# Feed-forward hidden-layer matmuls: rotating over three PSUM banks in the tail of the schedule once the attention scores are finished

A Trainium2 kernel in raw Bass, reviewed for correctness before it was run.

## The reference

~~~python
import numpy as np
import jax
import jax.numpy as jnp
def _softmax(x, axis=-1):
    return jax.nn.softmax(x, axis=axis)
def _gelu(x):
    return jax.nn.gelu(x, approximate=True)
def _silu(x):
    return jax.nn.silu(x)
def _sigmoid(x):
    return jax.nn.sigmoid(x)
def _layernorm(x, axis=-1, eps=1e-05):
    m = jnp.mean(x, axis=axis, keepdims=True)
    v = jnp.var(x, axis=axis, keepdims=True)
    return (x - m) / jnp.sqrt(v + eps)
def _scatter_add(tgt, idx, src, axis=0):
    return tgt.at[idx].add(src)
def _segment_sum(src, seg, n):
    return jax.ops.segment_sum(src, seg, n)
kernel_name = 'mk_seq_postln_d1_jaxref_r8_a02440'
def setup_inputs(seed: int=0):
    np.random.seed(seed)
    _w = jnp.asarray
    def _L0_attn_setup():
        import jax, jax.numpy as jnp
        import numpy as np
        import math
        D_MODEL = 128
        NUM_HEADS = 16
        D_HEAD = D_MODEL // NUM_HEADS
        N_FREQ = D_HEAD // 2 + 1
        COMPRESSION_RATIO = 0.5
        def _spectral_filter(t, mask):
            tf = jnp.fft.rfft(t, axis=-1)
            tf = tf * mask
            return jnp.fft.irfft(tf, n=t.shape[-1], axis=-1).astype(t.dtype)
        key = jax.random.key(seed)
        k_x, k_qkv, k_out, k_b, k_m = jax.random.split(key, 5)
        B, S = (2, 256)
        x = jax.random.normal(k_x, (B, S, D_MODEL), dtype=jnp.float32)
        w_qkv = jax.random.normal(k_qkv, (D_MODEL, 3 * D_MODEL), dtype=jnp.float32) / math.sqrt(D_MODEL)
        w_out = jax.random.normal(k_out, (D_MODEL, D_MODEL), dtype=jnp.float32) / math.sqrt(D_MODEL)
        b_out = jax.random.normal(k_b, (D_MODEL,), dtype=jnp.float32) * 0.01
        init_logit = math.log(COMPRESSION_RATIO / (1.0 - COMPRESSION_RATIO))
        mask_logits = init_logit + 0.1 * jax.random.normal(k_m, (N_FREQ,), dtype=jnp.float32)
        return {'x': x, 'w_qkv': w_qkv, 'w_out': w_out, 'b_out': b_out, 'mask_logits': mask_logits}
    _L0_attn_in = _L0_attn_setup()
    def _L0_ffn_setup():
        import jax, jax.numpy as jnp
        import numpy as np
        B, S, D, F, E = (2, 256, 128, 512, 8)
        LN_EPS = 1e-05
        def _layer_norm(x, gamma, beta):
            mu = jnp.mean(x, axis=-1, keepdims=True)
            var = jnp.mean(jnp.square(x - mu), axis=-1, keepdims=True)
            return (x - mu) * jax.lax.rsqrt(var + LN_EPS) * gamma + beta
        key = jax.random.key(seed)
        ks = jax.random.split(key, 8)
        def xavier(k, shape):
            fan_in, fan_out = (shape[-1], shape[-2])
            a = jnp.sqrt(6.0 / (fan_in + fan_out))
            return jax.random.uniform(k, shape, jnp.float32, -a, a)
        return {'tgt': jax.random.normal(ks[0], (B, S, D), jnp.float32), 'Wr': xavier(ks[1], (E, D)), 'br': jnp.zeros((E,), jnp.float32), 'W1': xavier(ks[2], (E, F, D)), 'b1': jnp.zeros((E, F), jnp.float32), 'W2': xavier(ks[3], (E, D, F)), 'b2': jnp.zeros((E, D), jnp.float32), 'gamma': jnp.ones((D,), jnp.float32), 'beta': jnp.zeros((D,), jnp.float32)}
    _L0_ffn_in = _L0_ffn_setup()
    _d = {'L0_attn_x': _L0_attn_in['x'], 'L0_attn_w_qkv': _L0_attn_in['w_qkv'], 'L0_attn_w_out': _L0_attn_in['w_out'], 'L0_attn_b_out': _L0_attn_in['b_out'], 'L0_attn_mask_logits': _L0_attn_in['mask_logits'], 'L0_ffn_Wr': _L0_ffn_in['Wr'], 'L0_ffn_br': _L0_ffn_in['br'], 'L0_ffn_W1': _L0_ffn_in['W1'], 'L0_ffn_b1': _L0_ffn_in['b1'], 'L0_ffn_W2': _L0_ffn_in['W2'], 'L0_ffn_b2': _L0_ffn_in['b2'], 'L0_ffn_gamma': _L0_ffn_in['gamma'], 'L0_ffn_beta': _L0_ffn_in['beta']}
    _x0 = _d['L0_attn_x']
    _d['L0_attn_x'] = jax.random.normal(jax.random.fold_in(jax.random.key(seed), 1), (8, 512, 128), dtype=_x0.dtype)
    del _x0
    return _d
def reference(L0_attn_x, L0_attn_w_qkv, L0_attn_w_out, L0_attn_b_out, L0_attn_mask_logits, L0_ffn_Wr, L0_ffn_br, L0_ffn_W1, L0_ffn_b1, L0_ffn_W2, L0_ffn_b2, L0_ffn_gamma, L0_ffn_beta):
    def _L0_attn_ref(x, w_qkv, w_out, b_out, mask_logits):
        import jax, jax.numpy as jnp
        import numpy as np
        import math
        D_MODEL = 128
        NUM_HEADS = 16
        D_HEAD = D_MODEL // NUM_HEADS
        N_FREQ = D_HEAD // 2 + 1
        COMPRESSION_RATIO = 0.5
        def _spectral_filter(t, mask):
            tf = jnp.fft.rfft(t, axis=-1)
            tf = tf * mask
            return jnp.fft.irfft(tf, n=t.shape[-1], axis=-1).astype(t.dtype)
        B, S, D = x.shape
        H, dh = (NUM_HEADS, D_HEAD)
        qkv = x @ w_qkv
        q, k, v = jnp.split(qkv, 3, axis=-1)
        to_heads = lambda t: t.reshape(B, S, H, dh).transpose(0, 2, 1, 3)
        q, k, v = (to_heads(q), to_heads(k), to_heads(v))
        mask = jax.nn.sigmoid(mask_logits)
        q = _spectral_filter(q, mask)
        k = _spectral_filter(k, mask)
        scores = jnp.einsum('bhqd,bhkd->bhqk', q, k) / math.sqrt(dh)
        attn = jax.nn.softmax(scores, axis=-1)
        out = jnp.einsum('bhqk,bhkd->bhqd', attn, v)
        out = out.transpose(0, 2, 1, 3).reshape(B, S, D)
        return out @ w_out + b_out
    def _L0_ffn_ref(tgt, Wr, br, W1, b1, W2, b2, gamma, beta):
        import jax, jax.numpy as jnp
        import numpy as np
        B, S, D, F, E = (2, 256, 128, 512, 8)
        LN_EPS = 1e-05
        def _layer_norm(x, gamma, beta):
            mu = jnp.mean(x, axis=-1, keepdims=True)
            var = jnp.mean(jnp.square(x - mu), axis=-1, keepdims=True)
            return (x - mu) * jax.lax.rsqrt(var + LN_EPS) * gamma + beta
        logits = jnp.einsum('bsd,ed->bse', tgt, Wr) + br
        top_v, top_i = jax.lax.top_k(logits, 2)
        top_w = jax.nn.softmax(top_v, axis=-1)
        n_exp = logits.shape[-1]
        router_w = jnp.sum(jax.nn.one_hot(top_i, n_exp, dtype=top_w.dtype) * top_w[..., None], axis=-2)
        h = jnp.einsum('bsd,efd->bsef', tgt, W1) + b1
        h = jax.nn.relu(h)
        o = jnp.einsum('bsef,edf->bsed', h, W2) + b2
        tgt2 = jnp.einsum('bsed,bse->bsd', o, router_w)
        return _layer_norm(tgt + tgt2, gamma, beta)
    x = L0_attn_x
    x = _layernorm(x + _L0_attn_ref(x, L0_attn_w_qkv, L0_attn_w_out, L0_attn_b_out, L0_attn_mask_logits), axis=-1)
    x = _layernorm(x + _L0_ffn_ref(x, L0_ffn_Wr, L0_ffn_br, L0_ffn_W1, L0_ffn_b1, L0_ffn_W2, L0_ffn_b2, L0_ffn_gamma, L0_ffn_beta), axis=-1)
    return x
_drawn_inputs = setup_inputs
def setup_inputs(seed=0):
    import zlib
    import numpy as np
    out = dict(_drawn_inputs(seed))
    spreads = {'L0_ffn_br': (0.0, 0.1),
     'L0_ffn_b1': (0.0, 0.1),
     'L0_ffn_b2': (0.0, 0.1),
     'L0_ffn_gamma': (1.0, 0.2),
     'L0_ffn_beta': (0.0, 0.1)}
    factors = {'L0_attn_b_out': 3.32, 'L0_attn_mask_logits': 23.25}
    for name, (base, spread) in spreads.items():
        noise = np.random.default_rng([zlib.crc32(name.encode()), seed]).standard_normal(out[name].shape)
        drawn = base * np.exp(spread * noise) if base else spread * noise
        out[name] = jnp.asarray(drawn.astype(out[name].dtype))
    for name, factor in factors.items():
        out[name] = (out[name] * factor).astype(out[name].dtype)
    return out
~~~

## The kernel before

This version passed the check below.

~~~python
from contextlib import ExitStack
import numpy as np
import concourse.bass as bass
from concourse import mybir
from concourse.alu_op_type import AluOpType as ALU
ACT = mybir.ActivationFunctionType
F32 = mybir.dt.float32
F32R = mybir.dt.float32r
I32 = mybir.dt.int32
X = mybir.AxisListType.X
NB = 8
S = 512
D = 128
H = 16
E = 8
SCALE = 1.0 / np.sqrt(8.0)
EPS = 1e-5
MAGIC = 0x5F3759DF
HS = 32
T_XIN = -16
T_Q, T_K = -12, -9
T_HALF = 7
T_V = 24
T_MX = 33
T_ST = 39
T_XR = 60
T_CHAIN = T_ST + 37
T_H = T_CHAIN + 12
WARM = {T_ST - 2: 8, T_ST + 1: 4}
LAG = 3
T_FIN = T_H + LAG + 33
class Counter:
    def __init__(self, sem):
        self.sem, self.n = sem, 0
    def mark(self, instruction):
        self.n += 1
        instruction.then_inc(self.sem, 1)
        return (self.sem, self.n)
class Dmas:
    def __init__(self, sem):
        self.sem, self.n = sem, 0
    def mark(self, instruction):
        self.n += 16
        instruction.then_inc(self.sem, 16)
        return (self.sem, self.n)
def build_program(nc, x, xT, wqkvT, wv, w_out, b_out, mlog, wrT, br, w1T, b1T, w2T, b2T, gamma, beta,
                  basis, ident_c, desc_c, out):
    with ExitStack() as ctx:
        def sb(name, shape, dt=F32):
            return ctx.enter_context(nc.sbuf_tensor(name, shape, dt))
        def psum(name):
            return ctx.enter_context(nc.psum_tensor(name, [128, 512], F32))
        def sem(name):
            return ctx.enter_context(nc.semaphore(name))
        pe, act, dve, pool, sp = nc.tensor, nc.scalar, nc.vector, nc.gpsimd, nc.sync
        cp, ca, cv, cg = (Counter(sem(n)) for n in ("c_pe", "c_act", "c_dve", "c_pool"))
        d_w = [Dmas(sem(f"d_w{i}")) for i in range(8)]
        d_x, d_xr, d_qw, d_q0, d_q1, d_mw, d_mr, d_o, d_ww, d_out = (
            [Dmas(sem(f"d_{n}{i}")) for i in range(2)]
            for n in ("x", "xr", "qw", "q0", "q1", "mw", "mr", "o", "ww", "out"))
        d_wb = [Dmas(sem(f"d_wb{i}")) for i in range(3)]
        seen = {}
        def need(engine, token):
            key = (id(engine), id(token[0]))
            if seen.get(key, 0) < token[1]:
                engine.wait_ge(token[0], token[1])
                seen[key] = token[1]
        psS = [psum(f"psS{i}") for i in range(2)]
        psT = [psum(f"psT{i}") for i in range(2)]
        psO, psH, psY, psM = psum("psO"), psum("psH"), psum("psY"), psum("psM")
        ident = sb("ident", [128, 128])
        desc = sb("desc", [128, 32])
        w1h, w1l, w2h, w2l = (sb(n, [128, 4096], F32R) for n in ("w1h", "w1l", "w2h", "w2l"))
        QK = [sb(f"QK{i}", [128, 2, 2048], F32R) for i in range(2)]
        P = sb("P", [128, 8, 512])
        hF = sb("hF", [128, 3, 512])
        hH = sb("hH", [128, 5, 512], F32R)
        hL = sb("hL", [128, 5, 512], F32R)
        Oe = sb("Oe", [128, 2, 512])
        Oc, Dc, On = (sb(n, [128, 512]) for n in ("Oc", "Dc", "On"))
        V = [sb(f"V{i}", [128, 4, 16, 16]) for i in range(2)]
        xTs = [sb(f"xTs{i}", [128, 512]) for i in range(2)]
        xr, R, fin = (sb(n, [128, 4, 128]) for n in ("xr", "R", "fin"))
        F = R
        qh = sb("qh", [128, 512], F32R)
        ql = sb("ql", [128, 512], F32R)
        mx = [sb(f"mx{i}", [128, 4, 16]) for i in range(2)]
        mh = sb("mh", [16, 2, 512], F32R)
        x1 = [sb(f"x1{i}", [128, 4, 128]) for i in range(2)]
        x1T = On
        x1h = [sb(f"x1h{i}", [128, 512], F32R) for i in range(2)]
        x1l = [sb(f"x1l{i}", [128, 512], F32R) for i in range(2)]
        accT = [sb(f"accT{i}", [128, 512]) for i in range(2)]
        tt = sb("tt", [128, 512])
        Wb = [sb(f"Wb{i}", [128, 512]) for i in range(3)]
        wTs = sb("wTs", [8, 512])
        wrs = sb("wrs", [128, 8])
        wqk_t, cm = Oc[:, 0:256], Oc[:, 256:384]
        wqk = sb("wqk", [128, 2, 128])
        wvs = sb("wvs", [128, 128])
        wos = sb("wos", [128, 128])
        bs = Oe[:].rearrange("p a b -> p (a b)")
        ml = sb("ml", [128, 8])
        b1s = sb("b1s", [128, 32])
        b2s = sb("b2s", [128, 8])
        bo, ga, be = (sb(n, [128, 128]) for n in ("bo", "ga", "be"))
        brs = sb("brs", [128, 8])
        lg, e1, t1, oh1, l2, oh2 = (sb(n, [128, 4, 8]) for n in ("lg", "e1", "t1", "oh1", "l2", "oh2"))
        rm = sb("rm", [128, 8, 4])
        wt = sb("wt", [128, 4, 8])
        stat = [sb(f"stat{i}", [128, 4, 6]) for i in range(3)]
        mvs = [sb(f"mvs{i}", [128, 4, 2]) for i in range(3)]
        sml = [sb(f"sml{i}", [128, 3, 4]) for i in range(3)]
        qk_dram = [nc.dram_tensor(f"qk_dram{i}", (4, 4, 8, 2048), F32, kind="Internal").ap() for i in range(2)]
        m_dram = [nc.dram_tensor(f"m_dram{i}", (16, 2, 512), F32, kind="Internal").ap() for i in range(2)]
        w_dram = [nc.dram_tensor(f"w_dram{i}", (8, 512), F32, kind="Internal").ap() for i in range(2)]
        xr_v = x.rearrange("b (t p) d -> b p t d", p=128)
        out_v = out.rearrange("b (t p) d -> b p t d", p=128)
        def rows(ap_row, n=128):
            return ap_row.partition_broadcast(n)
        T = {}
        def load(i, dst, src):
            T["w", i] = d_w[i].mark(sp.dma_start(dst, src))
        load(0, bs[:, 0:640], basis)
        load(0, wqk_t, wqkvT)
        load(0, ml[:, 0:5], rows(mlog))
        T["x", 0] = d_x[0].mark(sp.dma_start(xTs[0][:], xT[:, 0:512]))
        load(1, ident[:], ident_c)
        load(1, wvs[:], wv)
        load(3, P[:].rearrange("p a b -> p (a b)"), w1T)
        load(2, wos[:], w_out)
        load(2, bo[:], rows(b_out))
        load(5, wrs[:], wrT)
        load(5, brs[:], rows(br))
        load(5, b1s[:], b1T)
        load(5, b2s[:], b2T)
        load(5, ga[:], rows(gamma))
        load(5, be[:], rows(beta))
        load(5, desc[:], desc_c)
        for i in range(2):
            T["qk1", i] = cg.mark(pool.memset(QK[i][:, 1, :].bitcast(F32), 1.0))
        for i in range(2):
            T["v1", i] = cg.mark(pool.memset(V[i][:], 1.0))
        zero = cv.mark(dve.memset(R[:], 0.0))
        need(pe, zero)
        T["o0"] = cp.mark(pe.matmul(psO[:], R[:, 0, :], R[:].rearrange("p t d -> p (t d)"), start=True, stop=True))
        need(act, T["w", 0])
        T["sig"] = ca.mark(act.activation(ml[:, 0:5], ml[:, 0:5], ACT.Exp, scale=-1.0))
        need(dve, T["sig"])
        a = cv.mark(dve.tensor_scalar(ml[:, 0:5], ml[:, 0:5], 1.0, None, ALU.add))
        need(dve, a)
        a = cv.mark(dve.reciprocal(ml[:, 0:5], ml[:, 0:5]))
        need(dve, a)
        need(dve, T["w", 0])
        a = cv.mark(dve.tensor_scalar(cm, bs[:, 0:128], ml[:, 0:1], None, ALU.mult))
        for f in range(1, 5):
            need(dve, a)
            a = cv.mark(dve.scalar_tensor_tensor(out=cm, in0=bs[:, 128 * f:128 * f + 128], scalar=ml[:, f:f + 1],
                                                 in1=cm, op0=ALU.mult, op1=ALU.add))
        T["cm"] = a
        need(pe, T["cm"])
        for i in range(2):
            mm = pe.matmul(psM[:, 128 * i:128 * i + 128], wqk_t[:, 128 * i:128 * i + 128], cm, start=True, stop=True)
        T["fold"] = cp.mark(mm)
        need(act, T["fold"])
        ca.mark(act.mul(wqk[:, 0, :], psM[:, 0:128], float(SCALE)))
        T["wqk"] = ca.mark(act.copy(wqk[:, 1, :], psM[:, 128:256]))
        T["M"] = T["wqk"]
        def split(name, hi, lo):
            for i in range(8):
                c = slice(512 * i, 512 * i + 512)
                need(act, T["w", name])
                a = ca.mark(act.copy(hi[:, c], P[:, i, :]))
                need(pool, a)
                T["split", name] = cg.mark(pool.tensor_tensor(lo[:, c], P[:, i, :], hi[:, c], ALU.subtract))
        def split_weights():
            split(3, w1h, w1l)
            need(sp, T["split", 3])
            load(4, P[:].rearrange("p a b -> p (a b)"), w2T)
            split(4, w2h, w2l)
        def x_in(b):
            if b >= 2:
                need(sp, T["v_pe", b - 2])
            if b > 0:
                T["x", b] = d_x[b % 2].mark(sp.dma_start(xTs[b % 2][:], xT[:, 512 * b:512 * b + 512]))
        def residual_in(b):
            if b >= 1:
                need(sp, T["r1", b - 1])
            T["xr", b] = d_xr[b % 2].mark(sp.dma_start(xr[:], xr_v[b]))
            need(pool, T["xr", b])
            need(pool, T["w", 2])
            T["xb", b] = cg.mark(pool.tensor_tensor(xr[:], xr[:], bo[:].unsqueeze(1).to_broadcast([128, 4, 128]),
                                                    ALU.add))
        def m_take():
            while "M" not in T:
                yield 1
            token = T.pop("M")
            yield 1
            need(pe, token)
        def project(b, w):
            yield from m_take()
            need(pe, T["x", b])
            need(pe, T["wqk"])
            T["q_pe", b, w] = cp.mark(pe.matmul(psM[:], wqk[:, w, :], xTs[b % 2][:], start=True, stop=True))
            yield 1
            need(dve, T["q_pe", b, w])
            if "qw" in T:
                need(dve, T["qw"])
            T["q_h"] = cv.mark(dve.tensor_copy(qh[:], psM[:]))
            yield 1
            need(dve, T["q_h"])
            T["q_l", b, w] = cv.mark(dve.tensor_tensor(ql[:], psM[:], qh[:], ALU.subtract))
            T["M"] = T["q_l", b, w]
            need(sp, T["q_l", b, w])
            if b >= 2:
                need(sp, T["q1", b - 2])
            for plane, s in ((1 + w, qh), (3 * w, ql)):
                T["qw"] = d_qw[b % 2].mark(sp.dma_start(
                    qk_dram[b % 2][plane].rearrange("j d (g q) -> (j d g) q", g=4), s[:].bitcast(F32)))
            T["qw", b] = T["qw"]
            if w == 1:
                spread(b, 0)
        def spread(b, half):
            tile, dr, d = QK[b % 2], qk_dram[b % 2], (d_q0, d_q1)[half][b % 2]
            need(sp, T["qw", b])
            need(sp, T["qk1", b % 2])
            if b >= 2:
                need(sp, T["st_pe", b - 2, 8 * half + 7])
            c = slice(1024 * half, 1024 * half + 1024)
            for j in range(4):
                for r, planes in ((0, slice(1, 3)), (8, slice(1, 4, 2)), (16, slice(0, 3, 2))):
                    p = 32 * j + r
                    T["q%d" % half, b] = d.mark(sp.dma_start(
                        tile[p:p + 8, :, c].bitcast(F32), dr[planes, j, :, c].rearrange("w d q -> d w q")))
        def values(b):
            i = b % 2
            yield from m_take()
            need(pe, T["w", 1])
            for t in range(4):
                mm = pe.matmul(psM[:, 128 * t:128 * t + 128], xTs[i][:, 128 * t:128 * t + 128], wvs[:],
                               start=True, stop=True)
            T["v_pe", b] = cp.mark(mm)
            yield 2
            need(act, T["v_pe", b])
            need(act, T["v1", i])
            if b >= 2:
                need(act, T["pv_pe", b - 2, 3])
            T["v", b] = ca.mark(act.copy(V[i][:, :, :, 0:8], psM[:].rearrange("p (t h d) -> p t h d", t=4, h=16)))
            T["M"] = T["v", b]
        def s_pair(b, slot, p):
            g, t = divmod(slot, 4)
            tile = QK[b % 2]
            need(pe, T["q%d" % (g // 2), b])
            for j in (2 * p, 2 * p + 1):
                k = j % 2
                if ("smax", k) in T:
                    need(pe, T["smax", k])
                q0 = 512 * g + 128 * t
                T["s_pe", k] = cp.mark(pe.matmul(psS[k][:], tile[32 * j:32 * j + 24, 0, q0:q0 + 128],
                                                 tile[32 * j:32 * j + 24, 1, 512 * g:512 * g + 512],
                                                 start=True, stop=True))
        def row_max(b, slot, p, k):
            g, t = divmod(slot, 4)
            need(dve, T["s_pe", k])
            if b >= 2 and slot == 0:
                need(dve, T["mx_pe", b - 2])
            c = 4 * (2 * p + k) + g
            T["smax", k] = cv.mark(dve.tensor_reduce(mx[b % 2][:, t, c:c + 1], psS[k][:], X, ALU.max))
            T["max", b] = T["smax", k]
        def maxima(b):
            i = b % 2
            yield from m_take()
            need(pe, T["max", b])
            need(pe, T["w", 1])
            for t in range(4):
                mm = pe.transpose(psM[0:16, 128 * t:128 * t + 128], mx[i][:, t, :], ident[:])
            T["mx_pe", b] = cp.mark(mm)
            yield 1
            need(dve, T["mx_pe", b])
            if b > 0:
                need(dve, T["mw", b - 1])
            a = cv.mark(dve.tensor_scalar(mh[:, 0, :], psM[0:16, :], -1.0, None, ALU.mult))
            yield 1
            need(dve, a)
            T["mh", b] = cv.mark(dve.scalar_tensor_tensor(out=mh[:, 1, :], in0=psM[0:16, :], scalar=-1.0,
                                                          in1=mh[:, 0, :], op0=ALU.mult, op1=ALU.subtract))
            T["M"] = T["mh", b]
            need(sp, T["mh", b])
            if b >= 2:
                need(sp, T["mr", b - 2])
            T["mw", b] = d_mw[i].mark(sp.dma_start(m_dram[i], mh[:].bitcast(F32)))
            need(sp, T["mw", b])
            md = m_dram[i].rearrange("(j g) n q -> n j g q", g=4)
            for n in range(2):
                T["mr", b] = d_mr[i].mark(sp.dma_start(
                    QK[i][24 + n:128:32, 0, :].rearrange("p (g q) -> p g q", g=4).bitcast(F32), md[n]))
        def st_pair(b, slot, p):
            g, kt = divmod(slot, 4)
            tile = QK[b % 2]
            need(pe, T["mr", b])
            for j in (2 * p, 2 * p + 1):
                k = j % 2
                if ("exp", k) in T:
                    need(pe, T["exp", k])
                k0 = 512 * g + 128 * kt
                T["t_pe", k] = cp.mark(pe.matmul(psT[k][:], tile[32 * j:32 * j + 26, 1, k0:k0 + 128],
                                                 tile[32 * j:32 * j + 26, 0, 512 * g:512 * g + 512],
                                                 start=True, stop=True))
            T["st_pe", b, slot] = T["t_pe", 1]
        def exp_pair(b, slot, p):
            for j in (2 * p, 2 * p + 1):
                k = j % 2
                need(act, T["t_pe", k])
                ring = (slot * 4 + j) % 8
                need(act, T["pring", ring] if ("pring", ring) in T else T["split", 4])
                T["exp", k] = ca.mark(act.activation(P[:, ring, :], psT[k][:], ACT.Exp))
                T["p", b, slot, j] = (T["exp", k], ring)
        def weighted(b, slot):
            g, kt = divmod(slot, 4)
            need(pe, T["v", b])
            if kt == 0 and "oe" in T:
                need(pe, T["oe"])
            for j in range(4):
                tok, ring = T["p", b, slot, j]
                need(pe, tok)
                mm = pe.matmul(psO[32 * j:32 * j + 16, :], V[b % 2][:, kt, 4 * g + j, :], P[:, ring, :],
                               start=kt == 0, stop=kt == 3)
            tok = cp.mark(mm)
            for j in range(4):
                T["pring", T["p", b, slot, j][1]] = tok
            if kt == 3:
                T["pv_pe", b, g] = tok
                need(act, tok)
                if ("og", g % 2) in T:
                    need(act, T["og", g % 2])
                T["oe"] = ca.mark(act.copy(Oe[:, g % 2, :], psO[:]))
                need(sp, T["oe"])
                if b > 0 and g == 0:
                    need(sp, T["norm", b - 1])
                for j in range(4):
                    r = 32 * g + 8 * j
                    d_o[g % 2].mark(sp.dma_start(Oc[r:r + 8, :], Oe[32 * j:32 * j + 8, g % 2, :]))
                    T["og", g % 2] = d_o[g % 2].mark(sp.dma_start(Dc[r:r + 8, :], Oe[32 * j + 8:32 * j + 16, g % 2, :]))
        def rstd(n, mv):
            ve, rs, nt = sml[n][:, 0, :], sml[n][:, 1, :], sml[n][:, 2, :]
            def do(ins):
                a = cv.mark(ins)
                return a
            a = do(dve.tensor_scalar(ve, mv[:, :, 1], EPS, None, ALU.add))
            yield 1
            need(dve, a)
            a = do(dve.tensor_scalar(rs.bitcast(I32), ve.bitcast(I32), 1, None, ALU.logical_shift_right))
            yield 1
            need(dve, a)
            a = do(dve.tensor_scalar(rs.bitcast(I32), rs.bitcast(I32), -1, MAGIC, ALU.mult, ALU.add))
            for _ in range(3):
                yield 1
                need(dve, a)
                a = do(dve.tensor_tensor(nt, rs, rs, ALU.mult))
                yield 1
                need(dve, a)
                a = do(dve.scalar_tensor_tensor(out=nt, in0=nt, scalar=-0.5, in1=ve, op0=ALU.mult, op1=ALU.mult))
                yield 1
                need(dve, a)
                a = do(dve.scalar_tensor_tensor(out=rs, in0=nt, scalar=1.5, in1=rs, op0=ALU.add, op1=ALU.mult))
            T["rs", n] = a
        def layer_norm(n, engine, counter, dst, src, ready, free):
            st, mv = stat[n], mvs[n]
            need(dve, ready)
            if ("ln", n) in T:
                need(dve, T["ln", n])
            for t in range(4):
                a = cv.mark(dve.bn_stats(st[:, t, :], src[:, t, :]))
            yield 1
            need(dve, a)
            for t in range(4):
                a = cv.mark(dve.bn_aggr(mv[:, t, :], st[:, t, :]))
            yield 1
            need(dve, a)
            yield from rstd(n, mv)
            yield 1
            need(engine, T["rs", n])
            for tok in free:
                need(engine, tok)
            for t in range(4):
                a = counter.mark(engine.tensor_scalar(dst[:, t, :], src[:, t, :], mv[:, t, 0:1],
                                                      sml[n][:, 1, t:t + 1], ALU.subtract, ALU.mult))
            T["ln", n] = a
        def over(ap):
            return ap.unsqueeze(2).to_broadcast([128, 4, 8])
        def chain(b):
            i = b % 2
            need(dve, T["og", 0])
            need(dve, T["og", 1])
            a = cv.mark(dve.reciprocal(Dc[:], Dc[:]))
            yield 2
            need(dve, a)
            if b > 0:
                need(dve, T["log_pe", b - 1])
            T["norm", b] = cv.mark(dve.tensor_tensor(On[:], Oc[:], Dc[:], ALU.mult))
            yield 3
            yield from m_take()
            need(pe, T["norm", b])
            need(pe, T["w", 2])
            for t in range(4):
                mm = pe.matmul(psM[:, 128 * t:128 * t + 128], On[:, 128 * t:128 * t + 128], wos[:],
                               start=True, stop=True)
            T["out_pe", b] = cp.mark(mm)
            yield 2
            need(dve, T["out_pe", b])
            need(dve, T["xb", b])
            if ("ln", 1) in T:
                need(dve, T["ln", 1])
            T["r1", b] = cv.mark(dve.tensor_tensor(R[:], psM[:].rearrange("p (t d) -> p t d", t=4), xr[:], ALU.add))
            T["M"] = T["r1", b]
            yield 1
            yield from layer_norm(0, dve, cv, x1[i], R, T["r1", b], [T["x1_last", b - 2]] if b >= 2 else [])
            T["x1", b] = T["ln", 0]
            yield 2
            yield from m_take()
            need(pe, T["x1", b])
            for t in range(4):
                mm = pe.transpose(psM[:, 128 * t:128 * t + 128], x1[i][:, t, :], ident[:])
            T["x1_pe", b] = cp.mark(mm)
            yield 1
            need(dve, T["x1_pe", b])
            if b >= 2:
                need(dve, T["h_pe", b - 2])
            a = cv.mark(dve.tensor_copy(x1h[i][:], psM[:]))
            yield 1
            need(dve, a)
            T["x1l", b] = cv.mark(dve.tensor_tensor(x1l[i][:], psM[:], x1h[i][:], ALU.subtract))
            yield 1
            T["x1T", b] = cv.mark(dve.tensor_copy(x1T[:], psM[:]))
            T["M"] = T["x1T", b]
            yield 2
            yield from m_take()
            need(pe, T["x1T", b])
            need(pe, T["w", 5])
            for t in range(4):
                mm = pe.matmul(psM[:, 8 * t:8 * t + 8], x1T[:, 128 * t:128 * t + 128], wrs[:], start=True, stop=True)
            T["log_pe", b] = cp.mark(mm)
            yield 1
            need(dve, T["log_pe", b])
            need(dve, T["w", 5])
            dsc = desc[:].rearrange("p (t e) -> p t e", t=4)
            a = cv.mark(dve.tensor_tensor(lg[:], psM[:, 0:32].rearrange("p (t e) -> p t e", t=4),
                                          brs[:].unsqueeze(1).to_broadcast([128, 4, 8]), ALU.add))
            T["M"] = a
            for n, (l, oh) in enumerate(((lg, oh1), (l2, oh2))):
                yield 1
                need(dve, a)
                a = cv.mark(dve.tensor_reduce(rm[:, 2 * n, :], l[:], X, ALU.max))
                need(dve, a)
                a = cv.mark(dve.tensor_tensor(e1[:], l[:], over(rm[:, 2 * n, :]), ALU.is_ge))
                yield 1
                need(dve, a)
                a = cv.mark(dve.tensor_tensor(t1[:], e1[:], dsc, ALU.mult))
                need(dve, a)
                a = cv.mark(dve.tensor_reduce(rm[:, 2 * n + 1, :], t1[:], X, ALU.max))
                yield 1
                need(dve, a)
                a = cv.mark(dve.tensor_tensor(oh[:], t1[:], over(rm[:, 2 * n + 1, :]), ALU.is_equal))
                if n == 0:
                    need(dve, a)
                    a = cv.mark(dve.scalar_tensor_tensor(out=l2[:], in0=oh1[:], scalar=-3e38, in1=lg[:],
                                                         op0=ALU.mult, op1=ALU.add))
            T["gap"] = cv.mark(dve.tensor_tensor(rm[:, 4, :], rm[:, 2, :], rm[:, 0, :], ALU.subtract))
            yield 1
            need(act, T["gap"])
            T["gexp"] = ca.mark(act.activation(rm[:, 5, :], rm[:, 4, :], ACT.Exp))
            yield 3
            need(dve, T["gexp"])
            a = cv.mark(dve.tensor_scalar(rm[:, 6, :], rm[:, 5, :], 1.0, None, ALU.add))
            need(dve, a)
            a = cv.mark(dve.reciprocal(rm[:, 6, :], rm[:, 6, :]))
            yield 1
            need(dve, a)
            a = cv.mark(dve.tensor_tensor(rm[:, 7, :], rm[:, 5, :], rm[:, 6, :], ALU.mult))
            cv.mark(dve.tensor_tensor(oh1[:], oh1[:], over(rm[:, 6, :]), ALU.mult))
            yield 1
            need(dve, a)
            a = cv.mark(dve.tensor_tensor(oh2[:], oh2[:], over(rm[:, 7, :]), ALU.mult))
            yield 1
            need(dve, a)
            if b > 0:
                need(dve, T["wT_pe", b - 1])
            T["wt", b] = cv.mark(dve.tensor_tensor(wt[:], oh1[:], oh2[:], ALU.add))
            yield 1
            yield from m_take()
            need(pe, T["wt", b])
            for t in range(4):
                mm = pe.transpose(psM[0:8, 128 * t:128 * t + 128], wt[:, t, :], ident[:])
            T["wT_pe", b] = cp.mark(mm)
            yield 1
            need(act, T["wT_pe", b])
            if b > 0:
                need(act, T["ww", b - 1])
            T["wT", b] = ca.mark(act.copy(wTs[:], psM[0:8, :]))
            T["M"] = T["wT", b]
            need(sp, T["wT", b])
            if b >= 2:
                for k in range(3):
                    need(sp, T["wb", b - 2, 5 + k])
            T["ww", b] = d_ww[i].mark(sp.dma_start(w_dram[i], wTs[:]))
        def weight_rows(b, e):
            k = (8 * b + e) % 3
            need(sp, T["ww", b])
            if ("wfree", k) in T:
                need(sp, T["wfree", k])
            T["wb", b, e] = d_wb[k].mark(sp.dma_start(Wb[k][:], rows(w_dram[b % 2][e])))
        def hidden(b, m, alone):
            i = b % 2
            n = 32 * b + m
            need(pe, T["x1l", b])
            need(pe, T["split", 4])
            if "relu" in T:
                need(pe, T["relu"])
            c = slice(128 * m, 128 * m + 128)
            pe.matmul(psH[:], w1h[:, c], x1l[i][:], start=True, stop=False)
            pe.matmul(psH[:], w1l[:, c], x1h[i][:], start=False, stop=False)
            T["h_pe", b] = cp.mark(pe.matmul(psH[:], w1h[:, c], x1h[i][:], start=False, stop=True))
            need(act, T["h_pe", b])
            need(act, T["w", 5])
            if ("low", n - 3) in T:
                need(act, T["low", n - 3])
            if ("y_pe", n - 5) in T:
                need(act, T["y_pe", n - 5])
            ca.mark(act.activation(hF[:, n % 3, :], psH[:], ACT.Relu, bias=b1s[:, m:m + 1]))
            T["relu"] = ca.mark(act.activation(hH[:, n % 5, :], psH[:], ACT.Relu, bias=b1s[:, m:m + 1]))
            engine, counter = (dve, cv) if alone and m % 2 else (pool, cg)
            need(engine, T["relu"])
            if ("y_pe", n - 5) in T:
                need(engine, T["y_pe", n - 5])
            T["low", n] = counter.mark(engine.tensor_tensor(hL[:, n % 5, :], hF[:, n % 3, :], hH[:, n % 5, :],
                                                            ALU.subtract))
        def experts(b, m):
            n = 32 * b + m
            e, f = divmod(m, 4)
            need(pe, T["low", n])
            if f == 0 and "yw" in T:
                need(pe, T["yw"])
            c = slice(128 * m, 128 * m + 128)
            pe.matmul(psY[:], w2h[:, c], hL[:, n % 5, :], start=f == 0, stop=False)
            pe.matmul(psY[:], w2l[:, c], hH[:, n % 5, :], start=False, stop=False)
            T["y_pe", n] = cp.mark(pe.matmul(psY[:], w2h[:, c], hH[:, n % 5, :], start=False, stop=f == 3))
            if f == 3:
                T["y_last"] = T["y_pe", n]
        def weigh(b, e):
            i = b % 2
            k = (8 * b + e) % 3
            need(dve, T["y_last"])
            need(dve, T["wb", b, e])
            if e == 0:
                if b >= 2:
                    need(dve, T["fin_pe", b - 2])
                dst = accT[i]
            else:
                dst = tt
                if "ttfree" in T:
                    need(dve, T["ttfree"])
            T["yw"] = cv.mark(dve.scalar_tensor_tensor(out=dst[:], in0=psY[:], scalar=b2s[:, e:e + 1], in1=Wb[k][:],
                                                       op0=ALU.add, op1=ALU.mult))
            T["wfree", k] = T["yw"]
            if e > 0:
                need(pool, T["yw"])
                if e > 1:
                    need(pool, T["ttfree"])
                T["ttfree"] = cg.mark(pool.tensor_tensor(accT[i][:], accT[i][:], dst[:], ALU.add))
                T["acc", b] = T["ttfree"]
            T["weighed"] = 8 * b + e + 1
        def finish(b):
            i = b % 2
            yield from m_take()
            need(pe, T["acc", b])
            for t in range(4):
                mm = pe.transpose(psM[:, 128 * t:128 * t + 128], accT[i][:, 128 * t:128 * t + 128], ident[:])
            T["fin_pe", b] = cp.mark(mm)
            yield 2
            need(dve, T["fin_pe", b])
            need(dve, T["ln", 0])
            a = cv.mark(dve.tensor_tensor(F[:], psM[:].rearrange("p (t d) -> p t d", t=4), x1[i][:], ALU.add))
            T["M"] = a
            need(pool, T["x1_pe", b])
            need(pool, a)
            T["x1b"] = cg.mark(pool.tensor_tensor(x1[i][:], x1[i][:], be[:].unsqueeze(1).to_broadcast([128, 4, 128]),
                                                  ALU.add))
            yield 1
            yield from layer_norm(1, pool, cg, fin, F, a, [T["out", b - 1]] if b > 0 else [])
            a = T["ln", 1]
            need(pool, a)
            a = cg.mark(pool.tensor_tensor(fin[:], fin[:], ga[:].unsqueeze(1).to_broadcast([128, 4, 128]), ALU.mult))
            need(pool, a)
            a = cg.mark(pool.tensor_tensor(fin[:], fin[:], x1[i][:], ALU.add))
            T["x1_last", b] = a
            yield 20
            yield from layer_norm(2, pool, cg, fin, fin, a, [])
            need(sp, T["ln", 2])
            T["out", b] = d_out[i].mark(sp.dma_start(out_v[b], fin[:]))
        running = []
        def begin(task):
            running.append([task, 0])
        def tick():
            for item in list(running):
                if item[1] > 0:
                    item[1] -= 1
                    continue
                pause = next(item[0], None)
                if pause is None:
                    running.remove(item)
                else:
                    item[1] = pause - 1
        ahead = 0
        need(pe, T["w", 1])
        need(act, T["v1", 1])
        need(pe, T["x", 0])
        steps = [(G, G - T_H if G >= T_H else None) for G in range(-16, HS * (NB - 1) + T_FIN + 26)]
        for G, M in steps:
            for b in range(NB if G is not None else 0):
                s = G - HS * b
                if s == T_XIN:
                    x_in(b)
                if s == T_HALF:
                    spread(b, 1)
                if s == T_XR:
                    residual_in(b)
                for at, task in ((T_Q, lambda: project(b, 0)), (T_K, lambda: project(b, 1)), (T_V, lambda: values(b)),
                                 (T_MX, lambda: maxima(b)), (T_CHAIN, lambda: chain(b)), (T_FIN, lambda: finish(b))):
                    if s == at:
                        begin(task())
            if G in WARM:
                for _ in range(WARM[G]):
                    pe.matmul(psY[:], wvs[:], xTs[0][:], start=True, stop=True)
            if G == 0:
                split_weights()
            of = {}
            for name, clock, at in (("s", G, 0), ("st", G, T_ST), ("pv", G, T_ST + 2), ("h", M, 0), ("y", M, LAG)):
                if clock is not None and 0 <= clock - at < HS * NB:
                    of[name] = divmod(clock - at, HS)
            if M is not None and M - LAG > 0 and (M - LAG) % 4 == 0 and (M - LAG) // 4 <= 8 * NB:
                of["w"] = divmod((M - LAG) // 4 - 1, 8)
            if "w" in of:
                weigh(*of["w"])
            if ahead < 8 * NB and ("ww", ahead // 8) in T and T.get("weighed", 0) >= ahead - 2:
                weight_rows(*divmod(ahead, 8))
                ahead += 1
            if "st" in of:
                b, m = of["st"]
                st_pair(b, m // 2, m % 2)
                exp_pair(b, m // 2, m % 2)
            if "pv" in of and of["pv"][1] % 2 == 0:
                weighted(of["pv"][0], of["pv"][1] // 2)
            tick()
            if "h" in of:
                hidden(*of["h"], "st" not in of)
            if "s" in of:
                b, m = of["s"]
                s_pair(b, m // 2, m % 2)
                for k in range(2):
                    row_max(b, m // 2, m % 2, k)
                    tick()
            else:
                tick()
                tick()
            if "y" in of:
                experts(*of["y"])
            tick()
        assert not running
        for b in range(NB - 2, NB):
            need(sp, T["out", b])
            need(sp, T["qw", b])
            need(sp, T["mw", b])
            need(sp, T["ww", b])
def _constants():
    n = np.arange(8)
    k = (n[:, None] - n[None, :]) % 8
    basis = np.zeros((128, 5, 128), np.float32)
    for f in range(5):
        c = np.cos(2 * np.pi * f * k / 8) / 8 * (1 if f in (0, 4) else 2)
        for g in range(4):
            for j in range(4):
                h = 4 * g + j
                for a in range(8):
                    for d in range(8):
                        basis[8 * h + a, f, 32 * j + 4 * d + g] = c[a, d]
    desc = np.tile(np.arange(8, 0, -1, dtype=np.float32), (128, 4))
    return basis.reshape(128, 640), np.eye(128, dtype=np.float32), np.ascontiguousarray(desc)
def kernel(**inputs):
    import concourse.bacc as bacc
    from concourse.bass_utils import run_bass_kernel_spmd
    a = {k: np.asarray(v) for k, v in inputs.items()}
    x = a["L0_attn_x"]
    wqkv = a["L0_attn_w_qkv"]
    W1, W2, b1 = a["L0_ffn_W1"], a["L0_ffn_W2"], a["L0_ffn_b1"]
    basis, ident, desc = _constants()
    arrays = {
        "x": x,
        "xT": x.reshape(4096, 128).T,
        "wqkvT": np.concatenate([wqkv[:, 0:128].T, wqkv[:, 128:256].T], axis=1),
        "wv": wqkv[:, 256:384],
        "w_out": a["L0_attn_w_out"],
        "b_out": a["L0_attn_b_out"],
        "mlog": a["L0_attn_mask_logits"],
        "wrT": a["L0_ffn_Wr"].T,
        "br": a["L0_ffn_br"],
        "w1T": W1.reshape(4096, 128).T,
        "b1T": b1.reshape(32, 128).T,
        "w2T": W2.transpose(0, 2, 1).reshape(32, 128, 128).transpose(1, 0, 2).reshape(128, 4096),
        "b2T": a["L0_ffn_b2"].T,
        "gamma": a["L0_ffn_gamma"],
        "beta": a["L0_ffn_beta"],
        "basis": basis, "ident_c": ident, "desc_c": desc,
    }
    arrays = {f"in_{k}": np.ascontiguousarray(v) for k, v in arrays.items()}
    nc = bacc.Bacc("TRN2", target_bir_lowering=False, num_devices=1)
    args = [nc.dram_tensor(n, v.shape, mybir.dt.from_np(v.dtype), kind="ExternalInput").ap() for n, v in arrays.items()]
    args.append(nc.dram_tensor("out_dram", (8, 512, 128), F32, kind="ExternalOutput").ap())
    build_program(nc, *args)
    r = run_bass_kernel_spmd(nc, [arrays], core_ids=[0])
    return r.results[0]["out_dram"]
~~~

## The change

Late in the schedule no attention work is left, so the hidden-layer matmuls of the experts are paced by the single bank `psH`: each group waits until ScalarE has evacuated the one before it. The score banks `psS[0]` and `psS[1]` are idle by then. From trip `N_ALONE + 3` on, the hidden groups rotate over `psH`, `psS[0]` and `psS[1]`, and TensorE waits for the relu three trips back instead of the last one. Relu tokens are kept per trip so that this older token can be named.

~~~diff
--- before.py
+++ after.py
@@ -28,8 +28,9 @@
 T_H = T_CHAIN + 12
 WARM = {T_ST - 2: 8, T_ST + 1: 4}
 LAG = 3
 T_FIN = T_H + LAG + 33
+N_ALONE = HS * NB - (T_H - T_ST) + 2
 class Counter:
     def __init__(self, sem):
         self.sem, self.n = sem, 0
     def mark(self, instruction):
@@ -513,24 +514,26 @@
             i = b % 2
             n = 32 * b + m
             need(pe, T["x1l", b])
             need(pe, T["split", 4])
-            if "relu" in T:
-                need(pe, T["relu"])
+            bank = (psH, psS[0], psS[1])[n % 3 if n >= N_ALONE + 3 else 0]
+            before = ("relu", n - 3 if n >= N_ALONE + 3 else n - 1)
+            if before in T:
+                need(pe, T[before])
             c = slice(128 * m, 128 * m + 128)
-            pe.matmul(psH[:], w1h[:, c], x1l[i][:], start=True, stop=False)
-            pe.matmul(psH[:], w1l[:, c], x1h[i][:], start=False, stop=False)
-            T["h_pe", b] = cp.mark(pe.matmul(psH[:], w1h[:, c], x1h[i][:], start=False, stop=True))
+            pe.matmul(bank[:], w1h[:, c], x1l[i][:], start=True, stop=False)
+            pe.matmul(bank[:], w1l[:, c], x1h[i][:], start=False, stop=False)
+            T["h_pe", b] = cp.mark(pe.matmul(bank[:], w1h[:, c], x1h[i][:], start=False, stop=True))
             need(act, T["h_pe", b])
             need(act, T["w", 5])
             if ("low", n - 3) in T:
                 need(act, T["low", n - 3])
             if ("y_pe", n - 5) in T:
                 need(act, T["y_pe", n - 5])
-            ca.mark(act.activation(hF[:, n % 3, :], psH[:], ACT.Relu, bias=b1s[:, m:m + 1]))
-            T["relu"] = ca.mark(act.activation(hH[:, n % 5, :], psH[:], ACT.Relu, bias=b1s[:, m:m + 1]))
+            ca.mark(act.activation(hF[:, n % 3, :], bank[:], ACT.Relu, bias=b1s[:, m:m + 1]))
+            T["relu", n] = ca.mark(act.activation(hH[:, n % 5, :], bank[:], ACT.Relu, bias=b1s[:, m:m + 1]))
             engine, counter = (dve, cv) if alone and m % 2 else (pool, cg)
-            need(engine, T["relu"])
+            need(engine, T["relu", n])
             if ("y_pe", n - 5) in T:
                 need(engine, T["y_pe", n - 5])
             T["low", n] = counter.mark(engine.tensor_tensor(hL[:, n % 5, :], hF[:, n % 3, :], hH[:, n % 5, :],
                                                             ALU.subtract))
~~~

## The check

The check is the build for the chip, then a run in the instruction-level simulator with its race detector on. The run must end, and the outputs must be finite and agree with the reference within bounds. The ways it can end:

A. it passes
B. a data race: two accesses to the same memory (SBUF, PSUM or DRAM) that nothing orders, a PSUM bank conflict among them
C. a semaphore race: a wait that different increments can meet, or an increment or clear that is not ordered with a wait and can change what the wait sees
D. deadlock or hang: instructions wait on each other for ever, whether the build finds the cycle, the simulator stops, or the run times out
E. NaN or inf turns up in an output or on the way
F. wrong values: finite, but they differ from the reference by more than the check allows
G. a read of memory that was never written or still holds another tile's data, or an access out of bounds
H. the build refuses the kernel: no space, an operand or instruction that the hardware rules do not allow, or a check of the builder such as low-precision accumulation
I. the chip stops the program with an error

## The review, before the run

**Constants.** `T_ST` = 39, `T_CHAIN` = 76 and `T_H` = 88. `N_ALONE` = 256 − 49 + 2 = 209, so rotation starts at n = 212, in step G = 300. The bank is `(psH, psS[0], psS[1])[n % 3]`: 212 takes `psS[1]`, 213 takes `psH`, 214 takes `psS[0]`, 215 takes `psS[1]`, 216 takes `psH`.

**Handover of psS.** The last `s_pair` and `row_max` are at G = 255. `maxima(7)` starts at G = 257 and issues `need(pe, T["max", 7])`, the last DVE read of `psS`. TensorE therefore passes that wait long before G = 300. Safe.

**Steady rotation.** From n = 214 on, the previous user of the bank is either a score already covered above or trip n−3, and `("relu", n - 3)` is the second of its two ScalarE reads. 215 waits for 212 and 216 waits for 213. Safe.

**The seam, where trust is least.** Trips up to 211 all use `psH`. Trip 213 is the first rotated trip back in `psH`, so that bank's previous user is 211, only two trips earlier. The wait is `before = ("relu", n - 3 ...)`, which is relu 210. Trip 211 already waited for relu 210, so `need` finds it in `seen` and emits no wait at all.

Something else could still order the `start=True` matmul of 213 after relu 211. What TensorE does between the groups of 211 and 213:
- `experts(208)` needs `low` 208 (GpSimd) and, since f = 0, `yw`. That `yw` is emitted by `weigh(6, 3)` at the start of the same step, before `hidden(211)`. It precedes the DVE `low` 211 and carries nothing about relu 211.
- `hidden(212)` needs relu 209, already seen.
- `experts(209)` needs `low` 209 (m = 17, so on DVE). The `yw` wait already covers it.
- `chain(7)` begins at G = 300. Its reciprocal runs in tick 1, `yield 2` puts the `On` multiply in tick 3, and `yield 3` puts `m_take` in the second tick of G = 301. `need(pe, T["norm", 7])` would cover `low` 211 and so relu 211, but it comes after `hidden(213)`, which follows the first tick.
- `st` ended at G = 294, `weighted` at 295, and `finish(5)` did its TensorE work around G = 284. `finish(6)` starts at 316.

Nothing orders TensorE's write of `psH` for trip 213 after the two activations of trip 211 that read `psH`. Nine matmuls lie between the two hidden groups, so ScalarE may well finish first in simulated time and the values may be right. That is timing, not ordering. The Trainium skill's PSUM page says the chip neither arbitrates nor stalls when two engines meet in one bank and quadrant.

The seam would be right only if the first rotated n were 1 mod 3, so that `psH` came third; 212 is 2 mod 3. Waiting for relu n−1 during the first three rotated trips would also close it.

**Other places checked.**
- `hF` (ring of 3): ScalarE waits for `low` n−3. Unchanged.
- `hH` and `hL` (ring of 5): the writers wait for `y_pe` n−5. Unchanged.
- `T["relu"]` has no other reader, and `("relu", -1)` is absent at n = 0 as intended.
- Shapes: `psS` is [128, 512] F32 like `psH`. The group opens with `start=True`, so old scores are overwritten.
- Semaphores: the counters are still one per engine and monotone. Every wait names an instruction already emitted, so no cycle arises.
- `T["h_pe", b]` is still taken after the third matmul, so ScalarE reads a complete sum in the new bank.
- Numerics are unchanged.

**Chances.** A 8%, B 87%, C 1%, D 1%, E 0.5%, F 1.5%, G 0.5%, H 0.3%, I 0.2%.

Forecast: B.

## The result

The version failed with a data race.

~~~text
PsumBankConflict: PSUM bank conflict (core 0): Activation READ(psH) and the earlier PE WRITE(psH) both use PSUM bank 5, partitions 0-31, and nothing orders them: the earlier instruction is PE instruction #3039 and engine Activation is only synchronized with PE instructions through #3027. Two engines may not access one 2048-byte PSUM bank within the same 32-partition quadrant at the same time, reads included and whether or not their bytes overlap (here partitions 0-127 on PE and 0-127 on Activation): the bank is one single-ported RAM per partition and the hardware does not arbitrate. On trn2 the NEFF runs to completion and NRT reports TRAINIUM_NC_ERROR_TYPE_PSUM_COLLISION (NRT_EXEC_COMPLETED_WITH_ERR, code 1004), a colliding read can return corrupted data and a colliding Activation or DVE write is mostly dropped; measured for every pairing of a PE write, an Activation read or write and a DVE read or write in one block, clean across quadrants and across banks. Order the two with a semaphore wait, or put them on different banks. (neuron-cc's scheduler fences such pairs, in a pass concourse does not run; Tile serializes the accesses to each PSUM bank.)
Prior Instruction I-10742 :  PE Matmult out=[dt.float32@psH_set:[[512, 128], [1, 512]]] in=[dt.float32r@x1h0_set:[[512, 128], [1, 512]], dt.float32r@w1h_set+2688:[[4096, 128], [1, 128]]] start_tensor_calc=False stop_tensor_calc=True tile_size=(128, 128) tile_position=(0, 0)  update:S[c_pe]++1
Current Instruction I-10713 : ACT Activation wait:S[c_pool]>=342 out=[dt.float32@hF_set+512:[[1536, 128], [1, 512]]] in=[dt.float32@psH_set:[[512, 128], [1, 512]], dt.float32@b1s_set+19:[[32, 128], [1, 1]], 1, 0] func=ActivationFunctionType.Relu  update:S[c_act]++1
~~~

## The repair

A later version passed the same check. Against the failing version:

~~~diff
--- before.py
+++ after.py
@@ -26,10 +26,11 @@
 T_XR = 60
 T_CHAIN = T_ST + 37
 T_H = T_CHAIN + 12
+DUMMY = {}
 WARM = {T_ST - 2: 8, T_ST + 1: 4}
 LAG = 3
 T_FIN = T_H + LAG + 33
-N_ALONE = HS * NB - (T_H - T_ST) + 2
+N_ALONE = HS * NB - T_H + 3
 class Counter:
     def __init__(self, sem):
         self.sem, self.n = sem, 0
@@ -515,8 +516,11 @@
             n = 32 * b + m
             need(pe, T["x1l", b])
             need(pe, T["split", 4])
-            bank = (psH, psS[0], psS[1])[n % 3 if n >= N_ALONE + 3 else 0]
+            bank = (psH, psS[0], psS[1])[n % 3 if n >= N_ALONE else 0]
             before = ("relu", n - 3 if n >= N_ALONE + 3 else n - 1)
+            if n == N_ALONE:
+                need(pe, T["smax", 0])
+                need(pe, T["smax", 1])
             if before in T:
                 need(pe, T[before])
             c = slice(128 * m, 128 * m + 128)
@@ -631,6 +635,9 @@
                                  (T_MX, lambda: maxima(b)), (T_CHAIN, lambda: chain(b)), (T_FIN, lambda: finish(b))):
                     if s == at:
                         begin(task())
+            if G in DUMMY:
+                for _ in range(DUMMY[G]):
+                    pe.matmul(psY[:], w1h[:, 0:128], w1h[:, 0:512], start=True, stop=True)
             if G in WARM:
                 for _ in range(WARM[G]):
                     pe.matmul(psY[:], wvs[:], xTs[0][:], start=True, stop=True)
~~~

## Which parts matter

Each of these was run through the same check:

- only the part of the repair at lines 29 to 29 (from `WARM = {T_ST - 2: 8, T_ST + 1: 4}`) of the failing version: failed with a data race, as before
- only the part of the repair at lines 32 to 32 (from `N_ALONE = HS * NB - (T_H - T_ST) + 2`) of the failing version: failed with a data race, as before
- only the part of the repair at lines 518 to 520 (from `bank = (psH, psS[0], psS[1])[n % 3 if n >= N_ALONE + 3 else 0]`) of the failing version: passed the check

## Why

`N_ALONE` is 256 − 49 + 2 = 209, so the rotation in `bank = (psH, psS[0], psS[1])[n % 3 if n >= N_ALONE + 3 else 0]` starts at n = 212. Every trip up to 211 uses `psH`. Trip 212 takes `psS[1]` and trip 213 is back in `psH`.

In the same trips `before = ("relu", n - 3 if n >= N_ALONE + 3 else n - 1)` changes from one trip back to three. Trip 213 names relu 210, but the last user of its bank is 211. Trip 211 has already waited for relu 210, so `need` emits nothing. Two adjacent lines change the bank and the wait distance at the same n. The distance of three names the true previous user from n = 215 on, after a full round of the rotation; for trip 213 it does not.

The message fits trips 211 and 213 by count:
- The matmul reads `w1h_set+2688` = 128 · 21 with `x1h0`. That is m = 21 of an even batch; with b = 6, n = 213. It has `stop_tensor_calc=True`, so it is the third of its group.
- The activation uses bias column 19 and writes `hF_set+512`, ring slot 1. That is m = 19, n = 211, and 211 % 3 = 1.
- After #3027, up to and including #3039, come twelve PE instructions: `experts(208)`, `hidden(212)`, `experts(209)` and `hidden(213)`, three matmuls each. #3027 is then the last matmul of trip 211, the `h_pe` that ScalarE waits for.

TensorE's waits inside those twelve concern `low` 208, `low` 209, `yw` and old relus. None implies relu 211.

**What repairs it.** The part at lines 518 to 520 passes alone. There `N_ALONE` is still 209, and the rotation now starts at 209 while the wait stays at n − 1 for 209, 210 and 211. Trip 210 (`psH`) waits for relu 209, which covers 208, the bank's previous user. Trip 212 (`psS[1]`) waits for 209 and trip 213 (`psH`) waits for 210, each the true previous user of its bank. This is a real semaphore order, so it cures the fault and does not merely silence the check. It holds whatever `N_ALONE` is mod 3.

That part also contains the waits for `T["smax", 0]` and `T["smax", 1]`, and no run separates them. By the code they concern DVE reads of `psS`, not `psH`. At n = 209 (G = 297) TensorE has already passed `need(pe, T["max", b])` of `maxima(7)`. So they do not explain the cure; the bank line without them is not run.

**What does not.** `N_ALONE = HS * NB - T_H + 3` gives 171 and fails alone. With the old bank line the rotation then starts at 174, and 174 % 3 = 0 goes straight to `psH` with a wait for relu 171, while 172 and 173 also used `psH`. The seam is moved, not closed. In the full repair this line starts the rotation earlier, at G = 259, just after the last scores at G = 255; there the `smax` waits make the handover of `psS` explicit.

`DUMMY = {}` fails alone as before. The loop under `if G in DUMMY` emits nothing with an empty dictionary; that loop alone was not run.

**Not settled.** The message calls the PE write the earlier access, so the simulator handled the overwrite before the read. No times are printed, and no run shows whether the final values would have been wrong.

## On a chip

It can do harm on a chip: the Trainium skill's page "PSUM — Partial Sum Buffer" says a TensorE write and a ScalarE read in the same bank and quadrant at once raise `PSUM_COLLISION` (status 1004), and the read can return wrong data. If the `start=True` group of trip 213 lands before the relus of 211, these read the wrong trip's sums even without an overlap, as the code shows. Whether the timing on a chip would bring the two together is not shown.

## The review in hindsight

The forecast and the cause were right. The deciding step was to ask, for the first trip that returns to `psH`, who used that bank last: "that bank's previous user is 211, only two trips earlier", while the wait names relu 210. Listing TensorE's other waits between trips 211 and 213 then closed off accidental ordering. The twelve instructions after #3027, up to and including #3039, agree with that list.

The suggested cure, waiting for relu n−1 during the first three rotated trips, is in effect what the passing part at lines 518 to 520 does.

One remark was weaker: "ScalarE may well finish first in simulated time and the values may be right". No latencies were worked out for it, and the tool names the PE write as the earlier access. It did not bear on the letter, because the review rested on missing order and not on timing.

## What to carry to other kernels

When a ring of buffers starts in the middle of a schedule, check the seam apart from the steady state: for the first few trips, write down the actual last user of each bank and compare it with the token waited for. A wait for trip n−k need not name the bank's last user until the ring has gone round once, so check whether the first k rotated trips need the shorter wait. Moving the starting index did not help by itself here; the run with only the new `N_ALONE` still raced. Matmuls lying in between are not an order, and the PSUM skill page says the hardware does not arbitrate.
